# Order of the second-matrix weight conversion, the gathers and the scatters in the GpSimd loop of the experts phase

A Trainium2 kernel in raw Bass, reviewed for correctness before it was run.

## The reference

~~~python
import numpy as np
import jax
import jax.numpy as jnp
def _softmax(x, axis=-1):
    return jax.nn.softmax(x, axis=axis)
def _gelu(x):
    return jax.nn.gelu(x, approximate=True)
def _silu(x):
    return jax.nn.silu(x)
def _sigmoid(x):
    return jax.nn.sigmoid(x)
def _layernorm(x, axis=-1, eps=1e-05):
    m = jnp.mean(x, axis=axis, keepdims=True)
    v = jnp.var(x, axis=axis, keepdims=True)
    return (x - m) / jnp.sqrt(v + eps)
def _scatter_add(tgt, idx, src, axis=0):
    return tgt.at[idx].add(src)
def _segment_sum(src, seg, n):
    return jax.ops.segment_sum(src, seg, n)
kernel_name = 'mk_flamingo_gated_d1_seqx_r4_378b94'
def setup_inputs(seed: int=0):
    np.random.seed(seed)
    _w = jnp.asarray
    def _rec_inputs():
        import jax
        import jax.numpy as jnp
        _rk = jax.random.key(seed)
        x = 0.002226 + 0.9996 * jax.random.normal(jax.random.fold_in(_rk, 1), (16, 256, 256), jnp.float32)
        _lenS = 256 - jax.random.randint(jax.random.fold_in(_rk, 7), (16,), 0, max(1, 256 // 4) + 1, jnp.int32)
        _lenS2 = 256 - jax.random.randint(jax.random.fold_in(_rk, 8), (16,), 0, max(1, 256 // 4) + 1, jnp.int32)
        _ctx_1024P = jax.random.normal(jax.random.fold_in(_rk, 11), (16, 16, 256), jnp.float32)
        _ctx_1024c = jax.random.dirichlet(jax.random.fold_in(_rk, 511), 0.3 * jnp.ones((16,), jnp.float32), (16, 256))
        _ctx_1024t = jnp.einsum('bsk,bkd->bsd', _ctx_1024c, _ctx_1024P)
        _ctx_1024t = _ctx_1024t * jax.lax.rsqrt(jnp.mean(jnp.square(_ctx_1024t)) + 1e-12) * 0.953939
        ctx_1024 = -0.000125008 + 0.999885 * (_ctx_1024t + 0.3 * jax.random.normal(jax.random.fold_in(_rk, 611), (16, 256, 256), jnp.float32))
        _g = jax.random.normal(jax.random.fold_in(_rk, 9001), (2, 1), jnp.float32)
        _g = jnp.sign(_g) * jnp.maximum(jnp.abs(_g), 1.0) + (_g == 0) * 1.0
        g_xattn = _g[0]
        g_ffn = _g[1]
        return (x, ctx_1024, g_xattn, g_ffn)
    x, ctx_1024, g_xattn, g_ffn = _rec_inputs()
    def _L0_xattn_setup():
        import jax, jax.numpy as jnp
        import numpy as np
        B, M, N, DIM, DH, H = (8, 1024, 64, 256, 128, 8)
        INNER = DH * H
        EPS = 1e-05
        def _layernorm(x, g, b):
            mu = jnp.mean(x, axis=-1, keepdims=True)
            var = jnp.var(x, axis=-1, keepdims=True)
            return (x - mu) * jax.lax.rsqrt(var + EPS) * g + b
        key = jax.random.key(seed)
        ks = jax.random.split(key, 8)
        sd = 0.02
        return {'x': jax.random.normal(ks[0], (B, M, DIM), jnp.float32), 'latents': jax.random.normal(ks[1], (B, N, DIM), jnp.float32), 'gamma_media': jnp.ones((DIM,), jnp.float32), 'beta_media': jnp.zeros((DIM,), jnp.float32), 'gamma_lat': jnp.ones((DIM,), jnp.float32), 'beta_lat': jnp.zeros((DIM,), jnp.float32), 'Wq': jax.random.normal(ks[2], (DIM, INNER), jnp.float32) * sd, 'bq': jnp.zeros((INNER,), jnp.float32), 'Wkv': jax.random.normal(ks[3], (DIM, 2 * INNER), jnp.float32) * sd, 'bkv': jnp.zeros((2 * INNER,), jnp.float32), 'Wo': jax.random.normal(ks[4], (INNER, DIM), jnp.float32) * sd, 'bo': jnp.zeros((DIM,), jnp.float32)}
    _L0_xattn_all = _L0_xattn_setup()
    _L0_xattn_in = {k: v for k, v in _L0_xattn_all.items() if k in ('gamma_media', 'beta_media', 'gamma_lat', 'beta_lat', 'Wq', 'bq', 'Wkv', 'bkv', 'Wo', 'bo')}
    del _L0_xattn_all
    def _L0_ffn_setup():
        import jax, jax.numpy as jnp
        import numpy as np
        TOP_K = 2
        TEMP = 1.0
        key = jax.random.key(seed)
        ks = jax.random.split(key, 5)
        B, S, D, E = (4, 512, 256, 8)
        F = 4 * D
        x = jax.random.normal(ks[0], (B, S, D), dtype=jnp.float32)
        Wg = jax.random.normal(ks[1], (D, E), dtype=jnp.float32) * (1.0 / np.sqrt(D))
        bg = jnp.zeros((E,), dtype=jnp.float32)
        W1 = jax.random.normal(ks[2], (E, D, F), dtype=jnp.float32) * (1.0 / np.sqrt(D))
        b1 = jnp.zeros((E, F), dtype=jnp.float32)
        W2 = jax.random.normal(ks[3], (E, F, D), dtype=jnp.float32) * (1.0 / np.sqrt(F))
        b2 = jnp.zeros((E, D), dtype=jnp.float32)
        return {'x': x, 'Wg': Wg, 'bg': bg, 'W1': W1, 'b1': b1, 'W2': W2, 'b2': b2}
    _L0_ffn_all = _L0_ffn_setup()
    _L0_ffn_in = {k: v for k, v in _L0_ffn_all.items() if k in ('Wg', 'bg', 'W1', 'b1', 'W2', 'b2')}
    del _L0_ffn_all
    return {'x': x, 'ctx_1024': ctx_1024, 'g_xattn': g_xattn, 'g_ffn': g_ffn, 'L0_xattn_gamma_media': _L0_xattn_in['gamma_media'], 'L0_xattn_beta_media': _L0_xattn_in['beta_media'], 'L0_xattn_gamma_lat': _L0_xattn_in['gamma_lat'], 'L0_xattn_beta_lat': _L0_xattn_in['beta_lat'], 'L0_xattn_Wq': _L0_xattn_in['Wq'], 'L0_xattn_bq': _L0_xattn_in['bq'], 'L0_xattn_Wkv': _L0_xattn_in['Wkv'], 'L0_xattn_bkv': _L0_xattn_in['bkv'], 'L0_xattn_Wo': _L0_xattn_in['Wo'], 'L0_xattn_bo': _L0_xattn_in['bo'], 'L0_ffn_Wg': _L0_ffn_in['Wg'], 'L0_ffn_bg': _L0_ffn_in['bg'], 'L0_ffn_W1': _L0_ffn_in['W1'], 'L0_ffn_b1': _L0_ffn_in['b1'], 'L0_ffn_W2': _L0_ffn_in['W2'], 'L0_ffn_b2': _L0_ffn_in['b2']}
def reference(x, ctx_1024, g_xattn, g_ffn, L0_xattn_gamma_media, L0_xattn_beta_media, L0_xattn_gamma_lat, L0_xattn_beta_lat, L0_xattn_Wq, L0_xattn_bq, L0_xattn_Wkv, L0_xattn_bkv, L0_xattn_Wo, L0_xattn_bo, L0_ffn_Wg, L0_ffn_bg, L0_ffn_W1, L0_ffn_b1, L0_ffn_W2, L0_ffn_b2):
    import jax
    import jax.numpy as jnp
    def _L0_xattn_ref(x, latents, gamma_media, beta_media, gamma_lat, beta_lat, Wq, bq, Wkv, bkv, Wo, bo):
        import jax, jax.numpy as jnp
        import numpy as np
        B, M, N, DIM, DH, H = (8, 1024, 64, 256, 128, 8)
        INNER = DH * H
        EPS = 1e-05
        def _layernorm(x, g, b):
            mu = jnp.mean(x, axis=-1, keepdims=True)
            var = jnp.var(x, axis=-1, keepdims=True)
            return (x - mu) * jax.lax.rsqrt(var + EPS) * g + b
        b = x.shape[0]
        xn = _layernorm(x, gamma_media, beta_media)
        ln = _layernorm(latents, gamma_lat, beta_lat)
        q = ln @ Wq + bq
        kv_input = jnp.concatenate([xn, ln], axis=1)
        kv = kv_input @ Wkv + bkv
        k, v = jnp.split(kv, 2, axis=-1)
        def to_heads(t):
            return t.reshape(b, t.shape[1], H, DH).transpose(0, 2, 1, 3)
        q, k, v = (to_heads(q), to_heads(k), to_heads(v))
        q = q * DH ** (-0.5)
        sim = jnp.einsum('bhid,bhjd->bhij', q, k)
        attn = jax.nn.softmax(sim, axis=-1)
        out = jnp.einsum('bhij,bhjd->bhid', attn, v)
        out = out.transpose(0, 2, 1, 3).reshape(b, -1, INNER)
        return out @ Wo + bo
    def _L0_ffn_ref(x, Wg, bg, W1, b1, W2, b2):
        import jax, jax.numpy as jnp
        import numpy as np
        TOP_K = 2
        TEMP = 1.0
        gates = (jnp.einsum('bsd,de->bse', x, Wg) + bg) / (TEMP + 1e-06)
        weights, indices = jax.lax.top_k(gates, TOP_K)
        weights = jax.nn.softmax(weights, axis=-1)
        h = jax.nn.silu(jnp.einsum('bsd,edf->bsef', x, W1) + b1)
        all_out = jnp.einsum('bsef,efd->bsed', h, W2) + b2
        gathered = jnp.take_along_axis(all_out, indices[..., None], axis=2)
        out = jnp.sum(gathered * weights[..., None], axis=2)
        return out
    x = x + jnp.tanh(g_xattn[0]) * _L0_xattn_ref(ctx_1024, _layernorm(x, axis=-1), L0_xattn_gamma_media, L0_xattn_beta_media, L0_xattn_gamma_lat, L0_xattn_beta_lat, L0_xattn_Wq, L0_xattn_bq, L0_xattn_Wkv, L0_xattn_bkv, L0_xattn_Wo, L0_xattn_bo)
    x = x + jnp.tanh(g_ffn[0]) * _L0_ffn_ref(_layernorm(x, axis=-1), L0_ffn_Wg, L0_ffn_bg, L0_ffn_W1, L0_ffn_b1, L0_ffn_W2, L0_ffn_b2)
    return x
_drawn_inputs = setup_inputs
def setup_inputs(seed=0):
    import zlib
    import numpy as np
    out = dict(_drawn_inputs(seed))
    spreads = {'L0_xattn_gamma_media': (1.0, 0.2),
     'L0_xattn_beta_media': (0.0, 0.345),
     'L0_xattn_gamma_lat': (1.0, 0.6),
     'L0_xattn_beta_lat': (0.0, 0.3),
     'L0_xattn_bq': (0.0, 0.8),
     'L0_xattn_bkv': (0.0, 0.1),
     'L0_xattn_bo': (0.0, 0.1),
     'L0_ffn_bg': (0.0, 0.1),
     'L0_ffn_b1': (0.0, 0.1),
     'L0_ffn_b2': (0.0, 0.1)}
    factors = {'L0_xattn_Wq': 4.826}
    for name, (base, spread) in spreads.items():
        noise = np.random.default_rng([zlib.crc32(name.encode()), seed]).standard_normal(out[name].shape)
        drawn = base * np.exp(spread * noise) if base else spread * noise
        out[name] = jnp.asarray(drawn.astype(out[name].dtype))
    for name, factor in factors.items():
        out[name] = (out[name] * factor).astype(out[name].dtype)
    return out
~~~

## The kernel before

This version deadlocked:

~~~text
DeadlockException: Deadlock detected!
simulate(): machine quiescent with 6 timeline(s) still parked — deadlock:
  core 0 I-18119: parked on SemWait { wait: SyncWait { sync_type: semaphore, id: 187, ant_name: Some("w1_lo"), wait_mode: sem_ge_imm, wait_value: Some(10), wait_reg: None }, receive_overhead_ns: 12 }
  core 0 I-2073: parked on SemWait { wait: SyncWait { sync_type: semaphore, id: 200, ant_name: Some("y_out"), wait_mode: sem_ge_imm, wait_value: Some(1), wait_reg: None }, receive_overhead_ns: 8 }
  core 0 I-29165: parked on SemWait { wait: SyncWait { sync_type: semaphore, id: 188, ant_name: Some("w2_hi"), wait_mode: sem_ge_imm, wait_value: Some(23), wait_reg: None }, receive_overhead_ns: 7 }
  core 0 I-29167: parked on DeviceAcquire { device: Engine { engine: DVE, component: WAIT_STAGE }, role: OTHER, parts: DeviceParts { mask: 65535, mode: 0 } }
  core 0 I-30947: parked on SemWait { wait: SyncWait { sync_type: semaphore, id: 187, ant_name: Some("w1_lo"), wait_mode: sem_ge_imm, wait_value: Some(12), wait_reg: None }, receive_overhead_ns: 0 }
  core 0 I-5363: parked on SemWait { wait: SyncWait { sync_type: semaphore, id: 193, ant_name: Some("hidden"), wait_mode: sem_ge_imm, wait_value: Some(10), wait_reg: None }, receive_overhead_ns: 4 }
  Core 0: PL waits for DVE, DVE waits for PL.
[cut]
~~~

Parts that the change does not touch are left out, as marked.

~~~python
from contextlib import ExitStack
import concourse.bass as bass
from concourse import mybir
F32 = mybir.dt.float32
F32R = mybir.dt.float32r
I32 = mybir.dt.int32
U32 = mybir.dt.uint32
ALU = mybir.AluOpType
ACT = mybir.ActivationFunctionType
AX_X = mybir.AxisListType.X
P = 128
B, T, D = 16, 256, 256
H, DH = 8, 128
INNER = H * DH
KEYS = 2 * T
E, F, TOP = 8, 1024, 2
TEMP = 1.0 + 1e-06
EPS = 1e-5
SCALE = float(DH) ** -0.5
KD = D // P
TT = T // P
JT = KEYS // P
STEPS = B * H
TOKENS = B * T
TOK_TILES = TOKENS // P
PAIRS = TOKENS * TOP
SUB = 2
TILE = SUB * P
N_TILES = (PAIRS + E * (TILE - 1)) // TILE
N_SUB = N_TILES * SUB
ROW = D + E
LIST_TILES = TOKENS // P
LISTS = (E - 1) * LIST_TILES + N_SUB
HALF = INNER // 2
FT = F // P
PB = 2
PAIR_N = FT // PB
PAIR_W = PB * P
N_RAW, N_W1S, N_PH, N_HS, N_HT, N_XT, N_XG, N_YO = 2, 3, 3, 2, 3, 2, 2, 2
LAG = 2
LEAD = 2
RING = 3
W2_FIRST = 4
A_STEP = 3
B_STEP = 0
Z_STEP = 2
R_STEP = 1
T_STEP = 3
G_STEP = 4
E_STEP = 5
W_STEP = 6
L_STEP = 7
# ... lines 53 to 88 left out
def build(nc, A):
# ... lines 90 to 96 left out
    with ExitStack() as top:
        def sem(name):
            return top.enter_context(nc.semaphore(name))
        def alloc(stack, name, shape, dt=F32):
            return stack.enter_context(nc.sbuf_tensor(name, shape, dt))
# ... lines 102 to 139 left out
        dram = dict(
            xhat=nc.dram_tensor("xhat_rows", (TOKENS + P, ROW), F32, kind="Internal").ap(),
            lists=nc.dram_tensor("expert_lists", (LISTS, P), F32, kind="Internal").ap(),
# ... lines 143 to 205 left out
def attention(nc, program, A, sem, sems, alloc, early, step, work, lists, ident, iota8, lane, dram,
              before, steps, number, hi_number, read_number):
    with ExitStack() as ctx:
        def sb(name, shape, dt=F32):
            return alloc(ctx, name, shape, dt)
        def bank(name):
            return ctx.enter_context(nc.psum_tensor(name, [P, 512], F32))
# ... lines 213 to 307 left out
        N_ROUTING = 6
        N_PAD = 2 + -(-LISTS // P)
        N_AFFINE, N_BIAS, N_SMALL = 4, 3, TT + 3
# ... lines 311 to 779 left out
                own.wait()
                own.mark(dve.tensor_reduce(placef[:, :, :], ranked[:, :, :, :].rearrange("p k e t -> p k t e"),
                                           AX_X, ALU.add))
                own.wait()
                if b:
                    dve.wait_ge(s_listed, 16 * TOP * TT * b)
                dve.tensor_copy(place[:, :], placef[:, :, :].rearrange("p k t -> p (k t)")).then_inc(s_place, 1)
            def find_rows():
                def do(instruction):
                    own.mark(instruction)
                    own.wait()
                own.wait()
                do(dve.tensor_scalar(tiles_i[:, :], start[:, :], float(TILE - 1), None, ALU.add))
                do(dve.tensor_scalar(tiles_i[:, :], tiles_i[:, :], TILE.bit_length() - 1, None,
                                     ALU.logical_shift_right))
                do(dve.tensor_copy(tiles[:, :], tiles_i[:, :]))
                do(dve.scalar_tensor_tensor(out=tiles[:, :], in0=iota8[:, :], scalar=-float(LIST_TILES // SUB),
                                            in1=tiles[:, :], op0=ALU.mult, op1=ALU.add))
                do(dve.tensor_scalar(tiles[:, :], tiles[:, :], 1.0, float(SUB), ALU.max, ALU.mult))
                own.mark(dve.tensor_scalar(extra[:, :], tiles[:, 0:E - 1], -1.0, float(LIST_TILES), ALU.mult, ALU.add))
                do(dve.tensor_tensor_scan(first[:, :], tiles[:, :], zero[:, :], 0.0, ALU.add, ALU.add))
                do(dve.tensor_scalar(gone[:, :], first[:, 0:E - 1], lane[:, 0:1], None, ALU.is_le))
                do(dve.scalar_tensor_tensor(out=gone[:, :], in0=gone[:, :], scalar=1.0, in1=extra[:, :],
                                            op0=ALU.mult, op1=ALU.mult, accum_out=skipped[:, :]))
                dve.tensor_tensor(row[:, :], lane[:, :], skipped[:, :], ALU.add).then_inc(s_row, 1)
            def weigh(b):
                dve.wait_ge(s_egap, b + 1)
                own.mark(dve.tensor_scalar(wsum[:, :], egap[:, :], 1.0, None, ALU.add))
                own.wait()
                own.mark(dve.reciprocal(w12[:, :, 0], wsum[:, :]))
                own.wait()
                own.mark(dve.tensor_tensor(w12[:, :, 1], w12[:, :, 0], egap[:, :], ALU.mult))
                own.wait()
                own.mark(dve.tensor_scalar(w12[:, :, :], w12[:, :, :], tgate[:, 1:2], None, ALU.mult))
                own.wait()
                for t in range(TT):
                    own.mark(dve.tensor_scalar(wtmp[:, t, :], onehot[:, 0, :, t], w12[:, t, 0:1], None, ALU.mult))
                own.wait()
                for t in range(TT):
                    last = dve.scalar_tensor_tensor(out=rows[b % 2][:, t, D:ROW], in0=onehot[:, 1, :, t],
                                                    scalar=w12[:, t, 1:2], in1=wtmp[:, t, :],
                                                    op0=ALU.mult, op1=ALU.add)
                last.then_inc(s_rows, 1)
            def residual(b):
                dve.wait_ge(s_proj, b + 1)
                dve.tensor_tensor(y[:, :, :], proj[:, :].rearrange("p (t d) -> p t d", t=TT), bo[:, :, :], ALU.add)\
                    .then_inc(s_projr, 1)
                dve.wait_ge(s_projr, b + 1)
                if b >= 2:
                    dve.wait_ge(s_x2st[b % 2], 16 * (b // 2))
                dve.scalar_tensor_tensor(out=x2[b % 2][:, :, :], in0=y[:, :, :], scalar=tgate[:, 0:1],
                                         in1=x_raw[b % 3][:, :, :], op0=ALU.mult, op1=ALU.add).then_inc(s_x2, 1)
                dve.wait_ge(s_x2, b + 1)
                moments("c", [x2[b % 2][:, t, :] for t in range(TT)], mv_c, s_mvc, s_xn, b)
            def maximum(n):
                for t in range(TT):
                    dve.wait_ge(s_score, TT * n + t + 1)
                    own.mark(dve.tensor_reduce(smax[:, n % 2, t:t + 1], score[t][:, :], AX_X, ALU.max))
                own.wait()
                dve.tensor_scalar(nbias[:, n % 2, :], smax[:, n % 2, :], -SCALE, None, ALU.mult).then_inc(s_max, 1)
            def reciprocal_sum(n):
                dve.wait_ge(s_exp, TT * (n + 1))
                dve.reciprocal(rsum[:, n % 2, :], ssum[:, n % 2, :]).then_inc(s_rsum, 1)
            prepare_a(0)
            lo_weights(dve, "dve", "k")
            prepare_b(0)
            lo_weights(dve, "dve", "q")
            dve.wait_ge(s_kvt0, 1)
            dve.tensor_tensor(kvt[0][1][:, :, :], zt[:, :, :], kvt[0][0][:, :, :].bitcast(F32), ALU.subtract)\
                .then_inc(s_kvt, 1)
            prepare_a(1)
            lo_weights(dve, "dve", "o")
            dve.wait_ge(s_bias, 16 * N_BIAS)
            for u in before:
                if u[0] not in "zt":
                    read_unit(*u)
            dve.wait_ge(s_small, 16 * N_SMALL)
            dve.wait_ge(s_tg, 1)
            dve.wait_ge(s_const, 2)
            dve.wait_ge(s_routing, N_ROUTING)
            own.mark(dve.memset(zero[:, :], 0.0))
            own.mark(dve.tensor_scalar(start[:, :], iota8[:, :], float(LIST_TILES * P), None, ALU.mult))
            own.wait()
            for i in range(STEPS + H):
                b, h = i // H, i % H
                if i < STEPS:
                    maximum(i)
                if 1 <= i <= STEPS:
                    for t in range(2):
                        dve.wait_ge(s_pthi, 2 * (i - 1) + t + 1)
                        dve.tensor_tensor(pt[1][:, 2 * t:2 * t + 2, :],
                                          turn[t][:, :].rearrange("p (j i) -> p j i", j=2),
                                          pt[0][:, 2 * t:2 * t + 2, :].bitcast(F32), ALU.subtract)\
                            .then_inc(s_ptlo, 1)
                for u in steps[i]:
                    if u[0] in "kq":
                        read_unit(*u)
                if i < STEPS:
                    reciprocal_sum(i)
                for u in steps[i]:
                    if u[0] in "vogr":
                        read_unit(*u)
                if h in (A_STEP - 1, A_STEP) and b + 2 < B:
                    prepare_a(b + 2, h - A_STEP + 1)
                if h == B_STEP and b + 1 < B:
                    prepare_b(b + 1)
                if b >= 1:
                    for at, part in ((R_STEP, residual), (G_STEP, largest), (E_STEP, choose), (W_STEP, weigh),
                                     (L_STEP, find_places)):
                        if h == at and not (part is weigh and b == B):
                            part(b - 1)
            find_rows()
            weigh(B - 1)
def experts(nc, program, A, sem, sems, work, lists, ident, iota8, dram):
    with ExitStack() as ctx:
        def bank(name):
            return ctx.enter_context(nc.psum_tensor(name, [P, 512], F32))
        w2_raw, w2, b2, w1_raw, w1s, hs, ht, xt, yo, ge, expf, names, xg, b1_raw = (
            work[n] for n in ("w2_raw", "w2", "b2", "w1_raw", "w1s", "hs", "ht", "xt", "yo", "ge", "expf", "names",
                              "xg", "b1_raw"))
        token, expert, mine, first, iota_t, row, wcol, wjunk, b1t = (
            lists[n] for n in ("token", "expert", "mine", "first", "iota_t", "row", "wcol", "wjunk", "b1t"))
        px = [bank(f"px{i}") for i in range(2)]
        ph = [bank(f"ph{i}") for i in range(N_PH)]
        py = [bank(f"py{i}") for i in range(2)]
        turned = bank("turned")
        N_PAIRS = N_TILES * PAIR_N
        W2_PIECES = E * PAIR_N
        W2_EARLY = W2_FIRST * PAIR_N
        s_g = [sem(f"gathered{i}") for i in range(N_XG)]
        s_names, s_turned, s_token, s_tables, s_b1t = (
            sem("names_in"), sem("names_turned"), sem("token_ready"), sem("tables"), sem("b1_turned"))
        s_w1hi, s_w1lo, s_w2hi, s_w2lo = sem("w1_hi"), sem("w1_lo"), sem("w2_hi"), sem("w2_lo")
        s_px, s_xhi, s_xlo = sem("x_turned"), sem("xt_hi"), sem("xt_lo")
        s_ph, s_silu, s_hhi, s_hlo = sem("hidden"), sem("hidden_act"), sem("ht_hi"), sem("ht_lo")
        s_l2, s_pyr, s_w, s_yo, s_add = sem("y_pair"), sem("y_read"), sem("w_ready"), sem("y_out"), sem("added")
        s_warm = sem("table_warm")
        def expert_of(eng, t):
            return eng.value_load(expert[0:1, SUB * t:SUB * t + 1], min_val=0, max_val=E - 1)
        def w2_piece(q):
            e, j = divmod(q, PAIR_N)
            blocks = slice(PB * j, PB * (j + 1))
            return e, w2_raw[:, e, blocks, :], w2[0][:, e, blocks, :], w2[1][:, e, blocks, :]
        @program("sync")
        def _(sp):
            def load_w1(t):
                e = expert_of(sp, t)
                if t >= N_RAW:
                    sp.wait_ge(s_w1lo, PAIR_N * (t - N_RAW + 1))
                sp.dma_start(w1_raw[t % N_RAW][:, :, :],
                             A["L0_ffn_W1"][bass.ds(e, 1), :, :].rearrange("o (k p) f -> p (o k) f", p=P))\
                    .then_inc(sems["w1"][t % N_RAW], 16)
            sp.wait_ge(s_tables, 3)
            sp.wait_ge(s_g[0], 16 * SUB)
            load_w1(1)
            sp.dma_start(b2[:, :], A["L0_ffn_b2"].rearrange("e d -> (e d)").partition_broadcast(P))\
                .then_inc(sems["b2"], 16)
            for e in range(W2_FIRST, E):
                sp.dma_start(w2_raw[:, e, :, :], w2_view(A, e)).then_inc(sems["w2"][e], 16)
            for t in range(N_RAW, N_TILES):
                load_w1(t)
        @program("gpsimd")
        def _(pool):
            def gather(t, s):
                if t >= N_XG:
                    pool.wait_ge(s_px, t - N_XG + 1)
                    pool.wait_ge(s_w, SUB * (t - N_XG + 1))
                u = SUB * t + s
                pool.indirect_dma_start(
                    out=xg[t % N_XG][s][:, :], out_offset=None, in_=dram["xhat"],
                    in_offset=bass.IndirectOffsetOnAxis(ap=token[:, u:u + 1].bitcast(U32), axis=0),
                ).then_inc(s_g[t % N_XG], 16)
            def scatter(t, s):
                u = SUB * t + s
                pool.wait_ge(s_yo, u + 1)
                if u:
                    pool.wait_ge(s_add, 16 * u)
                pool.indirect_dma_start(
                    out=A["out"], out_offset=bass.IndirectOffsetOnAxis(ap=token[:, u:u + 1].bitcast(U32), axis=0),
                    in_=yo[t % N_YO][:, s, :], in_offset=None, compute_op=ALU.add,
                ).then_inc(s_add, 16)
            def w2_hi(q):
                e, raw, hi, _ = w2_piece(q)
                pool.wait_ge(sems["w2"][e], 16)
                pool.tensor_copy(hi, raw).then_inc(s_w2hi, 1)
            pool.wait_ge(sems["row"], 1)
            pool.wait_ge(sems["listed"], 16 * TOP * TT * B)
            pool.indirect_dma_start(
                out=names[0:N_SUB, 0:P], out_offset=None, in_=dram["lists"],
                in_offset=bass.IndirectOffsetOnAxis(ap=row[0:N_SUB, :].bitcast(U32), axis=0),
            ).then_inc(s_names, 16)
            for i in range(2):
                pool.wait_ge(sems["x2st"][i], 16 * (B // 2))
                pool.wait_ge(sems["rowst"][i], 16 * (B // 2))
            pool.wait_ge(s_token, 1)
            for t in range(N_XG):
                for s in range(SUB):
                    gather(t, s)
            for n in range(N_PAIRS + PAIR_N):
                t, j = divmod(n, PAIR_N)
                if j == 0:
                    if t >= 2:
                        scatter(t - 2, 1)
                    if t + N_XG < N_TILES:
                        for s in range(SUB):
                            gather(t + N_XG, s)
                if j == 2 and t >= 1:
                    scatter(t - 1, 0)
                if W2_EARLY + n < W2_PIECES:
                    w2_hi(W2_EARLY + n)
            scatter(N_TILES - 1, 1)
            pool.wait_ge(s_add, 16 * N_SUB)
        @program("tensor")
        def _(pe):
            def turn_x(t):
                pe.wait_ge(s_g[t % N_XG], 16 * SUB * (t // N_XG + 1))
                if t >= 2:
                    pe.wait_ge(s_xlo, t - 1)
                for k in range(KD):
                    for s in range(SUB):
                        last = pe.transpose(px[t % 2][:, (k * SUB + s) * P:(k * SUB + s + 1) * P],
                                            xg[t % N_XG][s][:, k * P:(k + 1) * P], ident[:, :])
                last.then_inc(s_px, 1)
            def hidden(n):
                t, j = divmod(n, PAIR_N)
                if j == 0:
                    pe.wait_ge(s_xlo, t + 1)
                pe.wait_ge(s_w1lo, n + 1)
                if n >= N_PH:
                    pe.wait_ge(s_silu, n - N_PH + 1)
                for g in range(PB):
                    for k in range(KD):
                        last = product(pe, ph[n % N_PH][:, g * TILE:(g + 1) * TILE],
                                       [s[:, k, g * P:(g + 1) * P] for s in w1s[n % N_W1S]],
                                       [s[:, k, :] for s in xt[t % N_XT]], k == 0, k == KD - 1)
                last.then_inc(s_ph, 1)
            def out(n, e):
                t, j = divmod(n, PAIR_N)
                pe.wait_ge(s_hlo, n + 1)
                if t < E:
                    pe.wait_ge(s_w2lo, n + 1)
                if j == 0 and t >= 2:
                    pe.wait_ge(s_pyr, t - 1)
                for g in range(PB):
                    right = [s[:, bass.ds(e, 1), PB * j + g, :].rearrange("p o d -> p (o d)") for s in w2]
                    for s in range(SUB):
                        last = product(pe, py[t % 2][:, s * D:(s + 1) * D],
                                       [h[:, g, s * P:(s + 1) * P] for h in ht[n % N_HT]], right,
                                       j == 0 and g == 0 and s == 0, j == PAIR_N - 1 and g == PB - 1,
                                       skip_group_check=True)
                last.then_inc(s_l2, 1)
            pe.wait_ge(sems["b1"], 16)
            pe.wait_ge(sems["row"], 1)
            pe.transpose(turned[:, 0:E * FT], b1_raw[0:E * FT, :], ident[0:E * FT, 0:E * FT]).then_inc(s_b1t, 1)
            pe.wait_ge(s_names, 16)
            pe.transpose(py[1][:, 0:N_SUB], names[0:N_SUB, 0:P], ident[0:N_SUB, 0:N_SUB]).then_inc(s_turned, 1)
            turn_x(0)
            pe.wait_ge(s_tables, 3)
            e = {}
            for n in range(N_PAIRS + LAG):
                t, j = divmod(n, PAIR_N)
                if n < N_PAIRS:
                    if j == 0:
                        e[t] = expert_of(pe, t)
                    if j == 1 and t + 1 < N_TILES:
                        turn_x(t + 1)
                    hidden(n)
                if n >= LAG:
                    out(n - LAG, e[(n - LAG) // PAIR_N])
        @program("vector")
        def _(dve):
            def lo_x(t):
                dve.wait_ge(s_xhi, t + 1)
                hi, lo = xt[t % N_XT]
                dve.tensor_tensor(lo[:, :, :], px[t % 2][:, :].rearrange("p (k t) -> p k t", k=KD),
                                  hi[:, :, :].bitcast(F32), ALU.subtract).then_inc(s_xlo, 1)
            def w1_lo(n):
                t, j = divmod(n, PAIR_N)
                dve.wait_ge(s_w1hi, n + 1)
                hi, lo = w1s[n % N_W1S]
                dve.tensor_tensor(lo[:, :, :], w1_raw[t % N_RAW][:, :, j * PAIR_W:(j + 1) * PAIR_W],
                                  hi[:, :, :].bitcast(F32), ALU.subtract).then_inc(s_w1lo, 1)
            def w2_lo(q):
                _, raw, hi, lo = w2_piece(q)
                dve.wait_ge(s_w2hi, q + 1)
                dve.tensor_tensor(lo, raw, hi.bitcast(F32), ALU.subtract).then_inc(s_w2lo, 1)
            def lo_h(n):
                dve.wait_ge(s_hhi, n + 1)
                hi, lo = ht[n % N_HT]
                dve.tensor_tensor(lo[:, :, :], hs[n % N_HS][:, :, :], hi[:, :, :].bitcast(F32), ALU.subtract)\
                    .then_inc(s_hlo, 1)
            def take_weights(t):
                dve.wait_ge(s_g[t % N_XG], 16 * SUB * (t // N_XG + 1))
                for s in range(SUB):
                    u = SUB * t + s
                    if u:
                        dve.wait_ge(s_w, u)
                    dve.scalar_tensor_tensor(out=wjunk[:, :], in0=xg[t % N_XG][s][:, D:ROW], scalar=1.0,
                                             in1=mine[:, u, :], op0=ALU.mult, op1=ALU.mult,
                                             accum_out=wcol[:, u:u + 1]).then_inc(s_w, 1)
            def finish(t):
                e = expert_of(dve, t)
                dve.wait_ge(s_l2, PAIR_N * (t + 1))
                if t == 0:
                    dve.wait_ge(sems["b2"], 16)
                if t >= N_YO:
                    dve.wait_ge(s_add, 16 * SUB * (t - N_YO + 1))
                dve.tensor_tensor(yo[t % N_YO][:, :, :], py[t % 2][:, :].rearrange("p (s d) -> p s d", s=SUB),
                                  b2[:, bass.ds(e * D, D)].unsqueeze(1).to_broadcast([P, SUB, D]), ALU.add)\
                    .then_inc(s_pyr, 1)
                dve.wait_ge(s_pyr, t + 1)
                for s in range(SUB):
                    u = SUB * t + s
                    dve.wait_ge(s_w, u + 1)
                    dve.tensor_scalar(yo[t % N_YO][:, s, :], yo[t % N_YO][:, s, :], wcol[:, u:u + 1], None, ALU.mult)\
                        .then_inc(s_yo, 1)
            dve.wait_ge(sems["row"], 1)
            dve.tensor_tensor(ge[:, :, :], iota_t[:, :].unsqueeze(1).to_broadcast([P, E - 1, N_SUB]),
                              first[:, 0:E - 1].unsqueeze(2).to_broadcast([P, E - 1, N_SUB]), ALU.is_ge)\
                .then_inc(s_tables, 1)
            dve.wait_ge(s_tables, 1)
            dve.tensor_reduce(expf[:, :], ge[:, :, :].rearrange("p e t -> p t e"), AX_X, ALU.add).then_inc(s_tables, 1)
            dve.wait_ge(s_tables, 2)
            dve.tensor_copy(expert[:, :], expf[:, :]).then_inc(s_tables, 1)
            dve.tensor_tensor(mine[:, :, :], iota8[:, :].unsqueeze(1).to_broadcast([P, N_SUB, E]),
                              expf[:, :].unsqueeze(2).to_broadcast([P, N_SUB, E]), ALU.is_equal).then_inc(s_tables, 1)
            dve.wait_ge(s_b1t, 1)
            dve.tensor_copy(b1t[:, :], turned[:, 0:E * FT]).then_inc(s_b1t, 1)
            for n in range(LEAD):
                w1_lo(n)
            dve.wait_ge(s_turned, 1)
            dve.tensor_copy(token[:, :], py[1][:, 0:N_SUB]).then_inc(s_token, 1)
            for q in range(W2_EARLY):
                w2_lo(q)
            dve.wait_ge(s_tables, 4)
            lo_x(0)
            take_weights(0)
            for n in range(N_PAIRS + PAIR_N):
                t, j = divmod(n, PAIR_N)
                if n + LEAD < N_PAIRS:
                    w1_lo(n + LEAD)
                if j == 2 and t + 1 < N_TILES:
                    lo_x(t + 1)
                    take_weights(t + 1)
                if n < N_PAIRS:
                    lo_h(n)
                if W2_EARLY + n < W2_PIECES:
                    w2_lo(W2_EARLY + n)
                if j == 2 and t >= 1:
                    finish(t - 1)
        @program("scalar")
        def _(act):
            def hi_x(t):
                act.wait_ge(s_px, t + 1)
                if t >= N_XT:
                    act.wait_ge(s_ph, PAIR_N * (t - N_XT + 1))
                act.activation(xt[t % N_XT][0][:, :, :], px[t % 2][:, :].rearrange("p (k t) -> p k t", k=KD), ACT.Copy)\
                    .then_inc(s_xhi, 1)
            def w2_hi(q):
                e, raw, hi, _ = w2_piece(q)
                act.wait_ge(sems["w2"][e], 16)
                act.activation(hi, raw, ACT.Copy).then_inc(s_w2hi, 1)
            def w1_hi(n):
                t, j = divmod(n, PAIR_N)
                act.wait_ge(sems["w1"][t % N_RAW], 16 * (t // N_RAW + 1))
                if n >= N_W1S:
                    act.wait_ge(s_ph, n - N_W1S + 1)
                act.activation(w1s[n % N_W1S][0][:, :, :], w1_raw[t % N_RAW][:, :, j * PAIR_W:(j + 1) * PAIR_W],
                               ACT.Copy).then_inc(s_w1hi, 1)
            def silu(n, e):
                j = n % PAIR_N
                act.wait_ge(s_ph, n + 1)
                if n >= N_HS:
                    act.wait_ge(s_hlo, n - N_HS + 1)
                for g in range(PB):
                    last = act.activation(hs[n % N_HS][:, g, :], ph[n % N_PH][:, g * TILE:(g + 1) * TILE], ACT.Silu,
                                          bias=b1t[:, bass.ds(e * FT + (PB * j + g), 1)])
                last.then_inc(s_silu, 1)
            def hi_h(n):
                act.wait_ge(s_silu, n + 1)
                if n >= N_HT:
                    act.wait_ge(s_l2, n - N_HT + 1)
                act.activation(ht[n % N_HT][0][:, :, :], hs[n % N_HS][:, :, :], ACT.Copy).then_inc(s_hhi, 1)
            act.wait_ge(sems["row"], 1)
            act.activation(wjunk[:, :], iota8[:, :], ACT.Silu).then_inc(s_warm, 1)
            for n in range(LEAD):
                w1_hi(n)
            for q in range(W2_EARLY):
                w2_hi(q)
            hi_x(0)
            act.wait_ge(s_tables, 3)
            act.wait_ge(s_b1t, 2)
            e = {}
            for n in range(N_PAIRS):
                t, j = divmod(n, PAIR_N)
                if j == 0:
                    e[t] = expert_of(act, t)
                if n + LEAD < N_PAIRS:
                    w1_hi(n + LEAD)
                if j == 2 and t + 1 < N_TILES:
                    hi_x(t + 1)
                silu(n, e[t])
                hi_h(n)
_INS = ['x', 'ctx_1024', 'g_xattn', 'g_ffn', 'L0_xattn_gamma_media', 'L0_xattn_beta_media', 'L0_xattn_gamma_lat',
        'L0_xattn_beta_lat', 'L0_xattn_Wq', 'L0_xattn_bq', 'L0_xattn_Wkv', 'L0_xattn_bkv', 'L0_xattn_Wo',
        'L0_xattn_bo', 'L0_ffn_Wg', 'L0_ffn_bg', 'L0_ffn_W1', 'L0_ffn_b1', 'L0_ffn_W2', 'L0_ffn_b2']
def kernel(**inputs):
    import numpy as np
    import concourse.bacc as bacc
    from concourse.bass_utils import run_bass_kernel_spmd
    nc = bacc.Bacc("TRN2", target_bir_lowering=False, num_devices=1)
    arrays, aps = {}, {}
    for name in _INS:
        a = np.ascontiguousarray(inputs[name])
        arrays["in_" + name] = a
        aps[name] = nc.dram_tensor("in_" + name, a.shape, mybir.dt.from_np(a.dtype), kind="ExternalInput").ap()
    aps["out"] = nc.dram_tensor("out_rows", (TOKENS + P, D), F32, kind="ExternalOutput").ap()
# ... lines 1197 to 1200 left out
~~~

## The change

The GpSimd stream of the experts phase converts the later W2 pieces to their high halves, gathers token rows and scatter-adds finished rows. The change puts each trip's `w2_hi` ahead of that trip's gathers and scatters. VectorE's `w2_lo` of the same trip then no longer waits behind a scatter that itself waits for VectorE's `finish`. The circular wait between the two engines should go away with no change to the arithmetic.

~~~diff
--- before.py
+++ after.py
@@ -976,18 +976,18 @@
                 for s in range(SUB):
                     gather(t, s)
             for n in range(N_PAIRS + PAIR_N):
                 t, j = divmod(n, PAIR_N)
+                if W2_EARLY + n < W2_PIECES:
+                    w2_hi(W2_EARLY + n)
                 if j == 0:
                     if t >= 2:
                         scatter(t - 2, 1)
                     if t + N_XG < N_TILES:
                         for s in range(SUB):
                             gather(t + N_XG, s)
                 if j == 2 and t >= 1:
                     scatter(t - 1, 0)
-                if W2_EARLY + n < W2_PIECES:
-                    w2_hi(W2_EARLY + n)
             scatter(N_TILES - 1, 1)
             pool.wait_ge(s_add, 16 * N_SUB)
         @program("tensor")
         def _(pe):
~~~

## The check

The check is the build for the chip, then a run in the instruction-level simulator with its race detector on. The run must end, and the outputs must be finite and agree with the reference within bounds. The ways it can end:

A. it passes
B. a data race: two accesses to the same memory (SBUF, PSUM or DRAM) that nothing orders, a PSUM bank conflict among them
C. a semaphore race: a wait that different increments can meet, or an increment or clear that is not ordered with a wait and can change what the wait sees
D. deadlock or hang: instructions wait on each other for ever, whether the build finds the cycle, the simulator stops, or the run times out
E. NaN or inf turns up in an output or on the way
F. wrong values: finite, but they differ from the reference by more than the check allows
G. a read of memory that was never written or still holds another tile's data, or an access out of bounds
H. the build refuses the kernel: no space, an operand or instruction that the hardware rules do not allow, or a check of the builder such as low-precision accumulation
I. the chip stops the program with an error

## The review, before the run

**Counts.** `N_TILES` = 10232 // 256 = 39, `PAIR_N` = 4, `N_PAIRS` = 156, `W2_PIECES` = 32 and `W2_EARLY` = 16. ScalarE converts pieces 0 to 15. GpSimd converts pieces 16 to 31 on trips n = 0 to 15.

**The old cycle.** At n = 6 GpSimd sat in `scatter(0, 0)`, waiting for `y_out` ≥ 1. VectorE sat in `w2_lo(22)`, waiting for `w2_hi` ≥ 23, with `finish(0)` behind it. GpSimd now issues `w2_hi(22)` first, so that cycle is gone.

**Later trips.**
- At n = 8, `scatter(0, 1)` needs `finish(0)` from VectorE trip 6. `gather(4)` needs `s_px` ≥ 3 (PE trip 5) and `s_w` ≥ 6 (VectorE trip 6).
- At n = 10, `finish(1)` precedes `scatter(1, 0)`, and `w2_hi(26)` now precedes both.
- At n = 14, `finish(2)` needs `s_add` ≥ 32, which the scatters of trips 6 and 8 give.
- At the start, `w2_hi(16)` waits for `sems["w2"][4]`. SP loads that after `s_g[0]` ≥ 32, which needs only `gather(0, ·)`.
- No new cycle appears. The tail scatters end with `scatter(38, 1)`.

**`s_w2hi`, two producers (least trusted).** ScalarE's `w2_hi` and GpSimd's `w2_hi` both increment this one semaphore. VectorE waits by count: `dve.wait_ge(s_w2hi, q + 1)`. That is sound only if all 16 ScalarE increments precede GpSimd's first increment.

Before the change that order existed, indirectly. On trip 0 GpSimd ran `gather(2, s)` first, and it contains `pool.wait_ge(s_w, SUB * (t - N_XG + 1))`, that is `s_w` ≥ 2. VectorE raises `s_w` in `take_weights(0)`, after `for q in range(W2_EARLY): w2_lo(q)`. The 16 early waits were therefore all past.

Now `w2_hi(16)` runs before `gather(2, s)`. What precedes it:
- `pool.wait_ge(s_token, 1)`: VectorE raises this before the early `w2_lo` loop. It follows ScalarE's `w1_hi(0)` and `w1_hi(1)`, but none of its `w2_hi` calls.
- `gather(0, ·)` and `gather(1, ·)`: no waits inside, since t < `N_XG`.
- `sems["w2"][4]`: SP's chain is `s_tables` ≥ 3, `s_g[0]` ≥ 32, `load_w1(1)`, the b2 load, then the W2 load. None of it depends on ScalarE's `w2_hi` or on `w2_lo`.

GpSimd's increment is thus unordered with ScalarE's 16 and with VectorE's waits for 1 to 16. With 15 ScalarE increments and one from GpSimd the count is 16. `w2_lo(15)` may then read a high half that ScalarE has not written. A favourable timing does not create the missing order. Later GpSimd increments, from `w2_hi(17)` on, are still behind the `s_w` wait.

**Other resources checked.**
- The W2 pieces are disjoint slices, so GpSimd's write of piece 16 overlaps no early piece.
- `xg` reuse is guarded by `s_px` and `s_w`; `yo` reuse by `s_add` ≥ 32·(t − 1).
- `px` is guarded by `s_xlo`, `ph` by `s_silu`, and `py` by `s_pyr`. The borrowed `py[1]` is read into `token` before the `s_w2lo` counts that its first product waits for.
- `w1s`, `hs`, `ht` and `xt` are each guarded by their consumer's counter.
- `s_b1t` also has two producers, but VectorE waits for PE's increment before adding its own.
- Scatters are serialised by `s_add`, so accumulations on repeated rows do not overlap.
- Shapes, dtypes and arithmetic are unchanged. GpSimd's copy works SBUF to SBUF and touches no PSUM.

The race detector should object to `w2_hi`. It might instead report the resulting unordered access to the high half, which is the same fault as a data race.

Chances: A 11, B 9, C 70, D 3, E 1, F 3, G 1, H 1, I 1.

Forecast: C.

## The result

The version failed with a semaphore race.

~~~text
SemaphoreRace: Pool (I-2040) increments semaphore 188:w2_hi from 16 to 17 and is not ordered after DVE (I-29072)'s wait for it >= 1, which can be met by Activation (I-5100) (incremented it to 1) and also by this update: on hardware the wait may pass after either.
~~~

## The repair

A later version passed the same check. Against the failing version:

~~~diff
--- before.py
+++ after.py
@@ -907,19 +907,19 @@
         W2_PIECES = E * PAIR_N
         W2_EARLY = W2_FIRST * PAIR_N
         s_g = [sem(f"gathered{i}") for i in range(N_XG)]
         s_names, s_turned, s_token, s_tables, s_b1t = (
             sem("names_in"), sem("names_turned"), sem("token_ready"), sem("tables"), sem("b1_turned"))
         s_w1hi, s_w1lo, s_w2hi, s_w2lo = sem("w1_hi"), sem("w1_lo"), sem("w2_hi"), sem("w2_lo")
         s_px, s_xhi, s_xlo = sem("x_turned"), sem("xt_hi"), sem("xt_lo")
         s_ph, s_silu, s_hhi, s_hlo = sem("hidden"), sem("hidden_act"), sem("ht_hi"), sem("ht_lo")
         s_l2, s_pyr, s_w, s_yo, s_add = sem("y_pair"), sem("y_read"), sem("w_ready"), sem("y_out"), sem("added")
-        s_warm = sem("table_warm")
+        s_w2hi_late, s_warm = sem("w2_hi_late"), sem("table_warm")
         def expert_of(eng, t):
             return eng.value_load(expert[0:1, SUB * t:SUB * t + 1], min_val=0, max_val=E - 1)
         def w2_piece(q):
             e, j = divmod(q, PAIR_N)
             blocks = slice(PB * j, PB * (j + 1))
             return e, w2_raw[:, e, blocks, :], w2[0][:, e, blocks, :], w2[1][:, e, blocks, :]
         @program("sync")
         def _(sp):
             def load_w1(t):
@@ -955,19 +955,19 @@
                 if u:
                     pool.wait_ge(s_add, 16 * u)
                 pool.indirect_dma_start(
                     out=A["out"], out_offset=bass.IndirectOffsetOnAxis(ap=token[:, u:u + 1].bitcast(U32), axis=0),
                     in_=yo[t % N_YO][:, s, :], in_offset=None, compute_op=ALU.add,
                 ).then_inc(s_add, 16)
             def w2_hi(q):
                 e, raw, hi, _ = w2_piece(q)
                 pool.wait_ge(sems["w2"][e], 16)
-                pool.tensor_copy(hi, raw).then_inc(s_w2hi, 1)
+                pool.tensor_copy(hi, raw).then_inc(s_w2hi_late, 1)
             pool.wait_ge(sems["row"], 1)
             pool.wait_ge(sems["listed"], 16 * TOP * TT * B)
             pool.indirect_dma_start(
                 out=names[0:N_SUB, 0:P], out_offset=None, in_=dram["lists"],
                 in_offset=bass.IndirectOffsetOnAxis(ap=row[0:N_SUB, :].bitcast(U32), axis=0),
             ).then_inc(s_names, 16)
             for i in range(2):
                 pool.wait_ge(sems["x2st"][i], 16 * (B // 2))
                 pool.wait_ge(sems["rowst"][i], 16 * (B // 2))
@@ -1055,19 +1055,22 @@
                                   hi[:, :, :].bitcast(F32), ALU.subtract).then_inc(s_xlo, 1)
             def w1_lo(n):
                 t, j = divmod(n, PAIR_N)
                 dve.wait_ge(s_w1hi, n + 1)
                 hi, lo = w1s[n % N_W1S]
                 dve.tensor_tensor(lo[:, :, :], w1_raw[t % N_RAW][:, :, j * PAIR_W:(j + 1) * PAIR_W],
                                   hi[:, :, :].bitcast(F32), ALU.subtract).then_inc(s_w1lo, 1)
             def w2_lo(q):
                 _, raw, hi, lo = w2_piece(q)
-                dve.wait_ge(s_w2hi, q + 1)
+                if q < W2_EARLY:
+                    dve.wait_ge(s_w2hi, q + 1)
+                else:
+                    dve.wait_ge(s_w2hi_late, q - W2_EARLY + 1)
                 dve.tensor_tensor(lo, raw, hi.bitcast(F32), ALU.subtract).then_inc(s_w2lo, 1)
             def lo_h(n):
                 dve.wait_ge(s_hhi, n + 1)
                 hi, lo = ht[n % N_HT]
                 dve.tensor_tensor(lo[:, :, :], hs[n % N_HS][:, :, :], hi[:, :, :].bitcast(F32), ALU.subtract)\
                     .then_inc(s_hlo, 1)
             def take_weights(t):
                 dve.wait_ge(s_g[t % N_XG], 16 * SUB * (t // N_XG + 1))
                 for s in range(SUB):
~~~

## Which parts matter

Each of these was run through the same check:

- only the part of the repair at lines 916 to 916 (from `s_warm = sem("table_warm")`) of the failing version: failed with a semaphore race, as before
- the repair without its part at lines 964 to 964 (from `pool.tensor_copy(hi, raw).then_inc(s_w2hi, 1)`) of the failing version: failed with a semaphore race, as before
- the repair without its part at lines 1064 to 1064 (from `dve.wait_ge(s_w2hi, q + 1)`) of the failing version: deadlocked ("DeadlockException: Deadlock detected! / simulate(): machine quiescent with 11 timeline(s) still parked — deadlock: /   core 0 I-17823: parked on SemWait { wait: SyncWait { sync_type: semaphore, id: 187, ant_name: Some("w1_lo"), wait_mode: sem_ge_imm, wait_value: Some(4), wait_reg: None }, receive_overhead_ns: 12 }")

## Why

**The fault.** One semaphore, `s_w2hi`, is raised by two engines. ScalarE raises it for pieces 0 to 15 in `for q in range(W2_EARLY): w2_hi(q)`. GpSimd raises it for pieces 16 to 31 with `pool.tensor_copy(hi, raw).then_inc(s_w2hi, 1)`. VectorE tells the pieces apart only by count, in `dve.wait_ge(s_w2hi, q + 1)`.

The counts 1 to 16 name ScalarE's pieces only if GpSimd's first increment cannot come before ScalarE's sixteenth; an order that puts it after VectorE's sixteen early waits ensures that. Before the change that order existed by a side route. On trip 0 GpSimd ran `gather(2, s)` first, which holds `pool.wait_ge(s_w, SUB * (t - N_XG + 1))`, that is `s_w` ≥ 2. VectorE reaches that value in `take_weights(0)`, which its program places after `for q in range(W2_EARLY)` with `w2_lo(q)`.

The change puts `w2_hi(W2_EARLY + n)` ahead of the gathers. On trip 0 `w2_hi(16)` now follows, besides the waits on the attention phase's results and the `names` gather, which do not involve the early pieces:
- `pool.wait_ge(s_token, 1)`, which VectorE raises before its early `w2_lo` loop;
- gathers 0 and 1, which do not wait;
- `sems["w2"][4]`, a load whose chain does not involve the early pieces.

**The message.** The wait for ≥ 1 can only be `w2_lo(0)`, since q + 1 = 1 there. The update "from 16 to 17" is GpSimd's first, for piece 16, after ScalarE's sixteen. In this run the increments came in the wanted order. Nothing forced it, so GpSimd's increment could also have met the wait. Later GpSimd increments, from piece 17 on, still stand behind the `s_w` wait of trip 0.

**The repair.** GpSimd gets its own semaphore, `s_w2hi_late`, at line 964. At line 1064 `w2_lo` waits on `s_w2hi` for q < 16, and on `s_w2hi_late` for q − 16 + 1 otherwise. Each semaphore now has one producer that increments in program order, so each count again names one piece. This is a cure: the early waits can no longer be met by a GpSimd copy.

**The parts.**
- Line 916 alone only declares the semaphore, and the race stays. The other two parts need the name.
- Without line 964 GpSimd still raises `s_w2hi`, and the race stays.
- Without line 1064 the run deadlocks. `s_w2hi` then gets only 16 increments. In VectorE's code order, `w2_lo(16)` stands at the end of trip 0 and waits for 17; `w1_lo(3)`, which would raise `w1_lo` from 3 to 4, stands after it in trip 1. The printed timeline waits for `w1_lo` ≥ 4, so it waits for VectorE, which waits for an increment that no instruction gives.

**Not settled.** The printed line does not say which engine is parked on `w1_lo` ≥ 4: by the code it fits both SP's `load_w1(2)` and PE's `hidden(3)`. Placing `w2_hi` after trip 0's gathers but before the `j == 2` scatter would keep the old order with one semaphore; not run.

## On a chip

It could do harm: if GpSimd's copy finished before ScalarE's sixteenth, an early `w2_lo` could subtract a high half not yet written, and the second matmul would use a wrong low half with no error. This rests on the code and on the Trainium skill's "Trainium Architecture — The Big Picture", which says that engines run in parallel and synchronise only through semaphores. No run on a chip is shown, and in the simulated run the increments came in the safe order.

## The review in hindsight

The forecast was right, and so was the place. The deciding step was to ask what precedes `w2_hi(16)` after the move, and to notice that the order it lost lay in `gather(2, s)`: "Now `w2_hi(16)` runs before `gather(2, s)`." The review also saw that only this first GpSimd increment is exposed, because the later ones stay behind the `s_w` wait.

Its example, the wait for 16 in `w2_lo(15)`, differs from the wait for 1 that the tool named. Both belong to the sixteen waits that the review had called unordered, so this is no flaw. Its closing of the old deadlock agrees with the repaired version, which keeps the moved `w2_hi` and passes.

## What to carry to other kernels

When instructions are moved within an engine's stream to break a deadlock, list the waits they used to stand behind and ask which other ordering those waits supplied. Where two engines raise one semaphore and each count is meant to name one engine's work, check what keeps the second engine's first increment from coming before the first engine's last, and whether it is ordered after the waits meant for the first engine. Giving each producer its own semaphore removes that dependence, but the increments and the waits must be moved together: here one without the other left the race, and the other way round gave a deadlock.
